# A change to a kernel

A Trainium2 kernel in Tile. Each change is traced through the code before it is run; then its result is given, and at the end why.

## The kernel

This version passes the check below. Parts that the changes do not touch are left out, as marked.

~~~python
from contextlib import ExitStack
from functools import partial
import concourse.bass as bass
import concourse.tile as tile
from concourse import mybir
from concourse._compat import with_exitstack
from concourse.masks import make_identity
F32 = mybir.dt.float32
BF16 = mybir.dt.bfloat16
I32 = mybir.dt.int32
AF = mybir.ActivationFunctionType
ALU = mybir.AluOpType
AX = mybir.AxisListType
PSUM = bass.MemoryType.PSUM
DRAM = bass.MemoryType.DRAM
P = 128
EPS = 1e-5
@with_exitstack
def gnn_then_moe(
    ctx: ExitStack,
    tc: tile.TileContext,
    x: bass.AP,
# ... lines 23 to 30 left out
):
    nc = tc.nc
    N, D = x.shape
    NE = src.shape[0]
    E = wr.shape[1]
    KD = D // P
    WROW = wcat.shape[1]
    H = (WROW - 2 * KD - D) * P // (KD * P + D + 1)
    HC = H // P
    NT = -(-N // P)
    NPAD = NT * P
    LASTROWS = N - (NT - 1) * P
    GT = 7
    NG = NT // GT
    assert NT % GT == 0
    FULL = NE // P
    REST = NE - FULL * P
    NCH = FULL + (1 if REST else 0)
    CE = 14
    HALF = CE // 2
    BE = CE * P
    NBE = -(-NE // BE)
    LASTE = NE - (NBE - 1) * BE
    LASTC = -(-LASTE // P)
    NCOL = NBE * CE
    assert NBE <= P
    WIN = P
    NOWHERE = -1000000
    GC = 32
    LO = 64
    NHI = NPAD // LO
    NCP = -(-NCH // GC) * GC
    MW = D + 4
    NMSG = 28
    LEAD = 12
    TB = 256
    SB = TB // P
    NB = (2 * N + E * (TB - 1)) // TB
    GS = (6, 8, 8, 8, 7, 5, 3, 2, 2)
    assert sum(GS) == NT
    GMAX = max(GS)
    STEPN = BE * N / NE
    STEPN = int(STEPN * 16) / 16
    SLACK = 48.0
    CLOSE = []
    for t in range(NT):
        CLOSE.append(min(NBE - 1, max(0, -int(-((t + 1) * P + SLACK) // STEPN) - 1)))
    CLOSE[NT - 1] = NBE - 1
    for t in range(NT):
        for b in range(CLOSE[t] + 1, NBE):
            assert STEPN * b - SLACK >= (t + 1) * P or t == NT - 1
    SEGN, OVER = 1024, 256
    RING = SEGN + OVER
    NSEG = max(1, -(-(NPAD - OVER) // SEGN))
    def seg(b):
        return min(NSEG - 1, int(max(0.0, STEPN * b - SLACK) // SEGN))
    for t in range(NT):
        assert 0 <= t * P - SEGN * seg(CLOSE[t]) <= RING - P
    STEPS = []
    for g in range(len(GS) - 1):
        n = P * sum(GS[: g + 1])
        full = max(0, (2 * n - E * TB // 2 + TB // 4) // TB) if n > 8 * P else 0
        STEPS.append(full - sum(STEPS))
    n = P * sum(GS[:-1])
    SURE = min(sum(STEPS), max(0, (2 * n - E * (TB - 1)) // TB))
    STEPS.append(NB - SURE)
    LIKELY = -(-(2 * N + E * TB // 2) // TB) + 2 - sum(STEPS[:-1])
    PARTS = (LIKELY, 3, STEPS[-1] - LIKELY - 3)
    assert min(PARTS) > 0
    MMAX = max(STEPS)
    CAPR = -(-N // TB) * TB + TB
    BLANK = E * CAPR
    GONE = BLANK + TB
    NXS = GONE + 2 * P
    XW = D + 4
    OW2 = KD * H
    OB1 = OW2 + HC * D
    OG = OB1 + HC
    OB = OG + KD
    OB2 = OB + KD
    assert WROW == OB2 + D
    dram = ctx.enter_context(tc.tile_pool(name="dram", bufs=1, space=DRAM))
    const = ctx.enter_context(tc.tile_pool(name="const", bufs=1))
    route = ctx.enter_context(tc.tile_pool(name="route", bufs=1))
    ytab = dram.tile([NPAD, D], F32, name="ytab")
    stray = dram.tile([NPAD + P, MW], F32, name="stray")
    strayT = dram.tile([P, KD + 1, NPAD], F32, name="strayT")
    xs = dram.tile([NXS, XW], F32, name="xs")
    wr_sb = const.tile([P, KD, E], F32, name="wr_sb")
    gw_sb = const.tile([P, KD, D], F32, name="gw_sb")
    gb_sb = const.tile([P, D], F32, name="gb_sb")
    br_sb = const.tile([P, E], F32, name="br_sb")
    split = LASTROWS // 32 * 32
    edges = ctx.enter_context(tc.tile_pool(name="edges", bufs=1))
    srcT = edges.tile([P, NCOL], I32, name="srcT")
    relT = edges.tile([P, NCOL], F32, name="relT")
    win_i = edges.tile([1, NBE], I32, name="win_i")
    iota_w = edges.tile([P, WIN], F32, name="iota_w")
    def rsqrt(pool, v, n, tag, eps=None):
        if eps is not None:
            w = pool.tile([P, n], F32, tag=tag + "_w", name=tag + "_w")
            nc.vector.tensor_scalar(w, v, eps, None, op0=ALU.add)
            v = w
        half = pool.tile([P, n], I32, tag=tag + "_i", name=tag + "_i")
        nc.vector.tensor_scalar(half, v.bitcast(I32), 1, None, op0=ALU.logical_shift_right)
        guess = pool.tile([P, n], I32, tag=tag + "_g", name=tag + "_g")
        nc.vector.tensor_scalar(guess, half, -1.0, 1597463007.0, op0=ALU.mult, op1=ALU.add)
        y = guess.bitcast(F32)
        a = pool.tile([P, n], F32, tag=tag + "_a", name=tag + "_a")
        r = pool.tile([P, n], F32, tag=tag + "_r", name=tag + "_r")
        hv = pool.tile([P, n], F32, tag=tag + "_h", name=tag + "_h")
        nc.vector.tensor_scalar(hv, v, -0.5, None, op0=ALU.mult)
        for _ in range(3):
            if n == 1:
                nc.vector.scalar_tensor_tensor(a, y, hv, y, op0=ALU.mult, op1=ALU.mult)
            else:
                nc.vector.tensor_tensor(a, y, y, ALU.mult)
                nc.vector.tensor_tensor(a, a, hv, ALU.mult)
            nc.vector.scalar_tensor_tensor(r, a, 1.5, y, op0=ALU.add, op1=ALU.mult)
            y = r
        return r
    early_stack = ExitStack()
    early = early_stack.enter_context(tc.tile_pool(name="early", bufs=1))
    xres = early.tile([P, NT, D], F32, name="xres")
    dst_f = early.tile([NBE, BE], F32, name="dst_f")
    inside = early.tile([NBE, BE], F32, name="inside")
    flag_i = early.tile([1, 1], I32, name="flag_i")
    starts = list(range(0, NCP, GC))
    with tc.manual_schedule(), tc.tile_pool(
        name="hl", bufs=1
    ) as hl, tc.tile_pool(
        name="rows", bufs=1
    ) as rows, tc.tile_pool(
        name="s1o", bufs=2
    ) as s1o, tc.tile_pool(
        name="rowsp", bufs=2, space=PSUM
    ) as rowsp, tc.tile_pool(
        name="s1h", bufs=1, space=PSUM
    ) as s1h:
        flat = hl.tile([P, NCP], I32, name="src_flat")
        lo = hl.tile([P, NCP], BF16, name="src_lo")
        hi = hl.tile([P, NCP], BF16, name="src_hi")
        iota_lo = hl.tile([P, LO, GC], BF16, name="iota_lo")
        iota_hi = hl.tile([P, NHI, GC], BF16, name="iota_hi")
        in_rows = {n: rows.tile([NBE, BE], I32, name=f"{n}_rows") for n in ("src", "dst")}
        zeros = const.tile([P, SB * XW], F32, name="zeros")
# ... lines 177 to 203 left out
        for r0, r1 in ((0, split), (split, LASTROWS)):
            nc.sync.dma_start(
                xres[r0:r1, NT - 1, :], x[(NT - 1) * P + r0 : (NT - 1) * P + r1, :]
            )
        nc.sync.dma_start(gw_sb, gnn_w.rearrange("(k p) d -> p k d", p=P))
        nc.sync.dma_start(wr_sb, wr.rearrange("(k p) e -> p k e", p=P))
        nc.sync.dma_start(
            gb_sb, bass.AP(tensor=gnn_b.tensor, offset=gnn_b.offset, ap=[[0, P], [1, D]])
        )
        nc.sync.dma_start(
            br_sb, bass.AP(tensor=br.tensor, offset=br.offset, ap=[[0, P], [1, E]])
        )
        nc.sync.dma_start(
            xs[BLANK : BLANK + TB, :].rearrange("(p s) d -> p (s d)", p=P), zeros
        )
        sflat = strayT.rearrange("p k n -> p (k n)")
        whole = (KD + 1) * NPAD // 512 * 512
        nc.sync.dma_start(
            sflat[:, :whole].rearrange("p (a c) -> p a c", c=512),
            zeros[:, None, :512].to_broadcast([P, whole // 512, 512]),
        )
        if whole < (KD + 1) * NPAD:
            nc.sync.dma_start(sflat[:, whole:], zeros[:, : (KD + 1) * NPAD - whole])
        def steps_of(v, pattern, base=0, by=0):
            nc.gpsimd.iota(v, pattern=pattern, base=base, channel_multiplier=by,
                           allow_small_or_imprecise_dtypes=True)
        steps_of(iota_hi, [[1, NHI], [0, GC]])
        steps_of(iota_lo, [[1, LO], [0, GC]])
        ident = const.tile([P, P], F32, name="ident")
        make_identity(nc, ident)
        pcol = const.tile([P, 1], F32, name="pcol")
        steps_of(pcol, [[0, 1]], 0, 1)
        s_f = rows.tile([NBE, BE], F32, name="s_f")
        nc.gpsimd.tensor_copy(s_f, in_rows["src"])
        nc.gpsimd.tensor_copy(dst_f, in_rows["dst"])
        steps_of(iota_w, [[1, WIN]])
        pick = []
        for q in range(4):
            v = hl.tile([P, P], F32, name=f"pick{q}")
            nc.gpsimd.memset(v, 0.0)
            up = q // 2 * LO
            nc.gpsimd.tensor_copy(
                v[:, up : up + LO], ident.rearrange("p (v h) -> p h v", h=2)[:, q % 2, :]
            )
            pick.append(v)
        after = const.tile([P, P], F32, name="after")
        nc.gpsimd.memset(after, 1.0)
        nc.gpsimd.affine_select(
            out=after, in_=after, compare_op=ALU.is_gt, fill=0.0, base=0,
            pattern=[[1, P]], channel_multiplier=-1,
        )
        ones = const.tile([P, P], F32, name="ones")
        nc.gpsimd.memset(ones, 1.0)
        tok1 = const.tile([P, NT], F32, name="tok1")
        steps_of(tok1, [[P, NT]], 1, 1)
        order = const.tile([P, E], F32, name="order")
        steps_of(order, [[-1, E]], E)
        first_row = const.tile([P, E], F32, name="first_row")
        steps_of(first_row, [[CAPR, E]])
        step_no = const.tile([P, MMAX], F32, name="step_no")
        steps_of(step_no, [[1, MMAX]])
        for op, by, to in ((ALU.bitwise_and, LO - 1, lo), (ALU.logical_shift_right, 6, hi)):
            part = rows.tile([P, NCP], I32, tag="part", name="part")
            nc.vector.tensor_scalar(part, flat, by, None, op0=op)
            nc.vector.tensor_copy(to, part)
        hist = s1h.tile([P, 2 * NHI], F32, name="hist")
        chunks = iter(starts)
        HC2 = GC // 2
        def counts(m):
            for _, c0 in zip(range(m), chunks):
                oh_hi = s1o.tile([P, NHI, GC], BF16, tag="oh_hi", name="oh_hi")
                nc.vector.tensor_tensor(
                    oh_hi, iota_hi,
                    hi[:, None, c0 : c0 + GC].to_broadcast([P, NHI, GC]), ALU.is_equal,
                )
                oh_lo = s1o.tile([P, LO, GC], BF16, tag="oh_lo", name="oh_lo")
                nc.vector.tensor_tensor(
                    oh_lo, iota_lo,
                    lo[:, None, c0 : c0 + GC].to_broadcast([P, LO, GC]), ALU.is_equal,
                )
                by_lo = oh_lo.rearrange("p v (h c) -> p c (v h)", h=2)
                by_hi = oh_hi.rearrange("p v (h c) -> p c (v h)", h=2)
                for c in range(HC2):
                    nc.tensor.matmul(
                        hist, by_lo[:, c, :], by_hi[:, c, :],
                        start=(c0 + c == 0), stop=(c0 == starts[-1] and c == HC2 - 1),
                    )
        sums = rows.tile([P, NT], F32, name="sums")
        mean_n = rows.tile([P, NT], F32, name="mean_n")
        sqs = rows.tile([P, NT], F32, name="sqs")
        junk = rows.tile([P, D], F32, name="junk")
        srcP = srcT.rearrange("p (b j) -> p j b", j=CE)
        relP = relT.rearrange("p (b j) -> p j b", j=CE)
        def turn(v, to):
            for j0 in range(0, CE, 4):
                m = min(4, CE - j0)
                pt = rowsp.tile([P, 4, P], F32, tag="ptE", name="ptE")
                for j in range(j0, j0 + m):
                    nc.tensor.transpose(
                        pt[:, j - j0, :NBE], v[:, j * P : (j + 1) * P], ident[:NBE, :NBE]
                    )
                nc.scalar.copy(to[:, j0 : j0 + m, :], pt[:, :m, :NBE])
        counts(7)
        late = rows.tile([NBE, 1], F32, name="late")
        nc.vector.tensor_scalar(
            late, pcol[:NBE], STEPN, -SLACK, op0=ALU.mult, op1=ALU.add
        )
        base = rows.tile([NBE, 1], F32, name="base")
        nc.vector.memset(base, 0.0)
        for s in range(1, NSEG):
            nc.vector.scalar_tensor_tensor(
                base, late, float(SEGN * s), base, op0=ALU.is_ge, op1=ALU.add
            )
        nc.vector.tensor_scalar(base, base, float(SEGN), None, op0=ALU.mult)
        top = rows.tile([NBE, 1], F32, name="top")
        nc.vector.tensor_scalar(
            top, base, float(RING - WIN), float(NPAD - WIN), op0=ALU.add, op1=ALU.min
        )
        w_f = rows.tile([NBE, 1], F32, name="w_f")
        nc.vector.tensor_tensor(w_f, dst_f[:, 0:1], top, ALU.min)
        nc.vector.tensor_tensor(w_f, w_f, base, ALU.max)
        rel = rows.tile([NBE, BE], F32, name="rel")
        nc.vector.tensor_scalar(
            rel, dst_f, late, -100000.0, op0=ALU.is_lt, op1=ALU.mult
        )
        nc.vector.scalar_tensor_tensor(
            rel, rel, w_f, dst_f, op0=ALU.subtract, op1=ALU.add
        )
        win_f = rows.tile([NBE, 1], F32, name="win_f")
        nc.vector.tensor_tensor(win_f, w_f, base, ALU.subtract)
        for t in range(NT):
            nc.scalar.activation(junk, xres[:, t, :], AF.Identity,
                                 accum_out=sums[:, t : t + 1])
        counts(7)
        turn(s_f, srcP)
        turn(rel, relP)
        nc.vector.tensor_scalar(mean_n, sums, -1.0 / D, None, op0=ALU.mult)
        for t in range(NT):
            nc.scalar.activation(junk, xres[:, t, :], AF.Square, bias=mean_n[:, t : t + 1],
                                 accum_out=sqs[:, t : t + 1])
        counts(len(starts) - 15)
        nc.vector.tensor_scalar(sqs, sqs, 1.0 / D, None, op0=ALU.mult)
        rs0 = rsqrt(rows, sqs, NT, "rs0", EPS)
        counts(len(starts))
        hs = rows.tile([P, 2 * NHI], F32, name="hs")
        nc.vector.tensor_copy(hs, hist)
        parts4 = hs.rearrange("p (t q) -> p q t", q=4)
        pdeg = rowsp.tile([P, NT], F32, tag="ptE", name="pdeg")
        for q in range(4):
            nc.tensor.matmul(pdeg, pick[q], parts4[:, q, :], start=(q == 0), stop=(q == 3))
        deg = rows.tile([P, NT], F32, name="deg")
        nc.vector.tensor_scalar(deg, pdeg, 1.0, None, op0=ALU.max)
        scale0 = rsqrt(rows, deg, NT, "ns")
        nc.vector.tensor_tensor(scale0, scale0, rs0, ALU.mult)
        shift0 = rows.tile([P, NT], F32, name="shift0")
        nc.vector.tensor_tensor(shift0, mean_n, scale0, ALU.mult)
        for g in range(NG):
            for t in range(g * GT, (g + 1) * GT):
                if t % GT == 6:
                    nc.gpsimd.tensor_scalar(
                        xres[:, t, :], xres[:, t, :], scale0[:, t : t + 1],
                        shift0[:, t : t + 1], op0=ALU.mult, op1=ALU.add,
                    )
                elif t % GT < 4:
# ... lines 368 to 370 left out
                    )
                else:
                    nc.scalar.activation(xres[:, t, :], xres[:, t, :], AF.Identity,
                                         bias=shift0[:, t : t + 1], scale=scale0[:, t : t + 1])
            nc.sync.dma_start(
                ytab[g * GT * P : (g + 1) * GT * P, :].rearrange("(t p) d -> p t d", p=P),
                xres[:, g * GT : (g + 1) * GT, :],
            )
        wrow = rowsp.tile([1, P], F32, tag="wrow", bufs=1, name="wrow")
        nc.tensor.transpose(wrow[:, :NBE], win_f, ident[:NBE, :NBE])
        nc.vector.tensor_copy(win_i, wrow[:, :NBE])
        within = rows.tile([NBE, 1], F32, name="within")
        nc.vector.tensor_scalar(
            inside, rel, 0.0, float(WIN - 1), op0=ALU.max, op1=ALU.min
        )
        nc.vector.scalar_tensor_tensor(
            inside, inside, 0.0, rel, op0=ALU.add, op1=ALU.is_equal, accum_out=within,
        )
        total = rowsp.tile([P, 1], F32, tag="total", bufs=1, name="total")
        nc.tensor.matmul(total, ones[:NBE, :], within, start=True, stop=True)
        flag_f = rows.tile([1, 1], F32, name="flag_f")
        nc.vector.tensor_scalar(
            flag_f, total[0:1, :], -1.0, float(NE), op0=ALU.mult, op1=ALU.add
        )
        nc.vector.tensor_copy(flag_i, flag_f)
        dump_xs = const.tile([P, 2], F32, name="dump_xs")
        dump_out = const.tile([P, 2], F32, name="dump_out")
        valid = const.tile([P, 1], F32, name="valid")
        for s in range(2):
            nc.vector.tensor_scalar(
                dump_xs[:, s : s + 1], pcol, float(GONE + s * P), None, op0=ALU.add
            )
            nc.vector.tensor_scalar(
                dump_out[:, s : s + 1], pcol, float(N + 1 + s * P), None, op0=ALU.add
            )
        nc.vector.tensor_scalar(valid, pcol, float(LASTROWS), None, op0=ALU.is_lt)
    n_stray = nc.values_load(flag_i[0:1, 0:1], min_val=0, max_val=NCOL * P)
    with tc.If(n_stray > 0):
        with tc.tile_pool(name="sl", bufs=1) as sl, tc.tile_pool(
            name="slp", bufs=1, space=PSUM
        ) as slp:
            before = sl.tile([P, P], F32, name="before")
            nc.gpsimd.memset(before, 1.0)
            nc.gpsimd.affine_select(
                out=before, in_=before, compare_op=ALU.is_gt, fill=0.0, base=0,
                pattern=[[-1, P]], channel_multiplier=1,
            )
            dump = sl.tile([P, 1], F32, name="dump")
            nc.vector.tensor_scalar(dump, pcol, float(NPAD), None, op0=ALU.add)
            flats = stray.rearrange("(p r) c -> p (r c)", p=P)
            width = (NPAD + P) // P * MW
            for c0 in range(0, width, SB * XW):
                c1 = min(width, c0 + SB * XW)
                nc.sync.dma_start(flats[:, c0:c1], zeros[:, : c1 - c0])
            mine = sl.tile([P, NCOL], F32, name="mine")
            m3 = mine.rearrange("p (b j) -> p b j", j=CE)
            nc.vector.tensor_scalar(
                inside, inside, -1.0, 1.0, op0=ALU.mult, op1=ALU.add
            )
            nc.vector.scalar_tensor_tensor(
                dst_f, dst_f, 1.0, inside, op0=ALU.add, op1=ALU.mult
            )
            nc.vector.tensor_scalar(
                dst_f, dst_f, -1.0, -1.0, op0=ALU.add, op1=ALU.max
            )
            for j in range(CE):
                ptm = slp.tile([P, P], F32, tag="ptm", name="ptm")
                nc.tensor.transpose(
                    ptm[:, :NBE], dst_f[:, j * P : (j + 1) * P], ident[:NBE, :NBE]
                )
                nc.vector.tensor_copy(m3[:, :, j], ptm[:, :NBE])
            whole_row = sl.tile([P, MW], F32, name="whole_row")
            nc.vector.memset(whole_row[:, D:], 1.0)
            with tc.For_i(0, NCOL, 1) as c:
                scol = sl.tile([P, 1], I32, name="scol")
                nc.vector.tensor_copy(scol, srcT[:, bass.ds(c, 1)])
                dcol = sl.tile([P, 1], F32, name="dcol")
                nc.vector.tensor_copy(dcol, mine[:, bass.ds(c, 1)])
                raw = sl.tile([P, D], F32, name="raw")
# ... lines 450 to 454 left out
                dT = slp.tile([P, P], F32, name="dT")
                nc.tensor.transpose(dT, dcol.to_broadcast([P, P]), ident)
                same = sl.tile([P, P], F32, name="same")
# ... lines 458 to 460 left out
                earlier = sl.tile([P, P], F32, name="earlier")
                dup = sl.tile([P, 1], F32, name="dup")
# ... lines 463 to 466 left out
                first = sl.tile([P, 1], F32, name="first")
                nc.vector.tensor_scalar(first, dup, 0.0, None, op0=ALU.is_equal)
                keep = sl.tile([P, 1], F32, name="keep")
# ... lines 470 to 472 left out
                to = sl.tile([P, 1], F32, name="to")
                nc.vector.tensor_tensor(to, dcol, dump, ALU.subtract)
                nc.vector.tensor_tensor(to, to, keep, ALU.mult)
                to_i = sl.tile([P, 1], I32, name="to_i")
                nc.vector.tensor_tensor(to_i, to, dump, ALU.add)
                ps = slp.tile([P, MW], F32, name="ps")
                nc.tensor.matmul(ps, same, whole_row, start=True, stop=True)
                sums = sl.tile([P, MW], F32, name="sums")
# ... lines 481 to 486 left out
            for t in range(NT):
                back = sl.tile([P, MW], F32, tag="back", name="back")
                nc.sync.dma_start(back, stray[t * P : (t + 1) * P, :])
                ptb = slp.tile([P, KD + 1, P], F32, tag="ptb", name="ptb")
# ... lines 491 to 495 left out
                turned = sl.tile([P, KD + 1, P], F32, tag="turned", name="turned")
# ... lines 497 to 499 left out
    ringp = ctx.enter_context(tc.tile_pool(name="ring", bufs=2))
    msgp = ctx.enter_context(tc.tile_pool(name="msg", bufs=1))
    selp = ctx.enter_context(tc.tile_pool(name="sel", bufs=3))
    s3 = ctx.enter_context(tc.tile_pool(name="s3", bufs=2))
    r = ctx.enter_context(tc.tile_pool(name="r", bufs=1))
    wgt = ctx.enter_context(tc.tile_pool(name="wgt", bufs=2))
    fin = ctx.enter_context(tc.tile_pool(name="fin", bufs=2))
    fw = ctx.enter_context(tc.tile_pool(name="fw", bufs=2))
    fh = ctx.enter_context(tc.tile_pool(name="fh", bufs=1))
    mps = ctx.enter_context(tc.tile_pool(name="mps", bufs=2, space=PSUM))
    misc = ctx.enter_context(tc.tile_pool(name="misc", bufs=2, space=PSUM))
    ftp = ctx.enter_context(tc.tile_pool(name="ftp", bufs=1, space=PSUM))
    fhp = ctx.enter_context(tc.tile_pool(name="fhp", bufs=2, space=PSUM))
    fyp = ctx.enter_context(tc.tile_pool(name="fyp", bufs=1, space=PSUM))
# ... lines 514 to 519 left out
    cnt = [route.tile([P, E], F32, name=f"cnt{i}") for i in range(2)]
    gone_to = [route.tile([P, E], F32, name=f"gone_to{i}") for i in range(2)]
    left_i = route.tile([1, 1], I32, name="left_i")
    nc.vector.memset(cnt[0], 0.0)
    nc.vector.memset(gone_to[0], 0.0)
    msg = [msgp.tile([P, MW], F32, name=f"msg{i}") for i in range(NMSG)]
# ... lines 526 to 529 left out
    side = []
    batches = []
    def register(engine, ap, top):
        _, (v,) = nc.values_load_multi_w_load_instructions(
            ap, engines=(engine,), min_val=0, max_val=top,
            skip_runtime_bounds_check_because="made from counts that stay in range",
            bass_reorder=False,
        )
        return v
    def psum():
        return misc.tile([P, 512], F32, tag="misc", name="misc")
    ring = {}
    def open_segment(s):
        v = ring[s] = ringp.tile([P, KD + 1, RING], F32, tag="ring", name="ring")
        n0 = SEGN * s + (OVER if s else 0)
        n1 = min(NPAD, SEGN * s + RING)
        nc.sync.dma_start(v[:, :, n0 - SEGN * s : n1 - SEGN * s], strayT[:, :, n0:n1])
    def finish(b, pm):
        s = seg(b)
        ag = s3.tile([P, D + 1], F32, tag="ag", name="ag")
        nc.scalar.copy(ag, pm)
        if b and seg(b - 1) < s:
            nc.vector.tensor_copy(ring[s][:, :, :OVER], ring[s - 1][:, :, SEGN:])
        yield 0.0, 1
        pt = psum()[:, : (KD + 1) * P].rearrange("p (k q) -> p k q", q=P)
        for k in range(KD):
            nc.tensor.transpose(pt[:, k, :], ag[:, k * P : (k + 1) * P], ident)
        nc.tensor.matmul(
            pt[:, KD, :], ag[:, D : D + 1].to_broadcast([P, P]), ident,
            start=True, stop=True,
        )
        w = register(mybir.EngineType.DVE, win_i[0:1, b : b + 1], RING - WIN)
        nc.vector.tensor_tensor(
            ring[s][:, :, bass.ds(w, WIN)], ring[s][:, :, bass.ds(w, WIN)], pt, ALU.add
        )
        for t in range(NT):
            if CLOSE[t] == b:
                side.append([now[0] + 1, 1, tile_sums(t, ring[s], t * P - SEGN * s)])
        yield 0.7, 1
    place = {}
    for g, n in enumerate(GS):
        for i in range(n):
            place[sum(GS[:g]) + i] = (g, i)
    held = {}
    routed = [0]
    x_of = {}
    def fetch_x(t):
        x_t = x_of[t] = s3.tile([P, D], F32, tag="x_t", name="x_t", bufs=3)
        if t < NT - 1:
            nc.scalar.dma_start(x_t, x[t * P : (t + 1) * P, :])
        else:
            nc.vector.memset(x_t, 0.0)
            for r0, r1 in ((0, split), (split, LASTROWS)):
                nc.scalar.dma_start(x_t[r0:r1, :], x[t * P + r0 : t * P + r1, :])
    def tile_sums(t, sums, c0):
        g, i = place[t]
        if i == 0:
            held[g] = (
                s3.tile([P, GMAX, D], F32, tag="x2", name="x2"),
                s3.tile([P, GMAX, 2], F32, tag="mv1", name="mv1"),
            )
        x2, mv1 = held[g]
        x_t = x_of.pop(t)
        pw = psum()
        for k in range(KD):
            nc.tensor.matmul(
                pw[:, :D], sums[:, k, c0 : c0 + P], gw_sb[:, k, :],
                start=(k == 0), stop=(k == KD - 1),
            )
        nc.tensor.matmul(
            pw[:, D : D + 1], sums[0:1, KD, c0 : c0 + P], ones[0:1, 0:1],
            start=True, stop=True,
        )
        deg = s3.tile([P, 1], F32, tag="deg", name="deg")
        nc.vector.tensor_scalar(deg, pw[:, D : D + 1], 1.0, None, op0=ALU.max)
        nd = rsqrt(s3, deg, 1, "nd")
        h = s3.tile([P, D], F32, tag="h", name="h")
        nc.vector.scalar_tensor_tensor(
            h, pw[:, :D], nd, gb_sb, op0=ALU.mult, op1=ALU.add
        )
        nc.vector.scalar_tensor_tensor(
            x2[:, i, :], h, 0.0, x_t, op0=ALU.max, op1=ALU.add
        )
        st = s3.tile([P, 6], F32, tag="bnst", name="bnst")
        nc.vector.bn_stats(st, x2[:, i, :])
        nc.vector.bn_aggr(mv1[:, i, :], st)
        if t < NT - 1:
            parts = ((0, P),)
        else:
            parts = ((0, split), (split, LASTROWS))
        for r0, r1 in parts:
            d = nc.sync.dma_start(out[t * P + r0 : t * P + r1, :], x2[r0:r1, i, :])
            for o in adds:
                tc.declare_no_dep(d.ins, o.ins, reason="rows of other tokens")
            bases.append(d)
        yield 1.1, 1
        if i == GS[g] - 1:
            side.append([now[0] + 2, 2, route_group(g, t + 1 - GS[g], x2, mv1)])
    def running(bufs, first, n):
        a, d, i = first, 1, 0
        while d < n:
            b = bufs[i % 2]
            nc.vector.tensor_copy(b[:, :d], a[:, :d])
            nc.vector.tensor_tensor(b[:, d:n], a[:, d:n], a[:, : n - d], ALU.add)
            a, d, i = b, 2 * d, i + 1
        return a
    def route_group(g, t0, x2, mv1):
        n = GS[g]
        while routed[0] < g:
            yield 0.0, 1
        last_group = g == len(GS) - 1
        has_last = t0 + n == NT
        rs1 = rsqrt(s3, mv1[:, :n, 1], n, f"l1_{n}", EPS)
        rowt = s3.tile([P, GMAX, XW], F32, tag="rowt", name="rowt")
        mv2 = s3.tile([P, GMAX, 2], F32, tag="mv2", name="mv2")
        logits = r.tile([P, GMAX, E], F32, tag="logits", name="logits")[:, :n, :]
        turned = {}
        for q in range(n + 2):
            if q < n:
                nc.vector.tensor_scalar(
                    rowt[:, q, :D], x2[:, q, :], mv1[:, q, 0:1], rs1[:, q : q + 1],
                    op0=ALU.subtract, op1=ALU.mult,
                )
                st = s3.tile([P, 6], F32, tag="bnst", name="bnst")
                nc.vector.bn_stats(st, rowt[:, q, :D])
                nc.vector.bn_aggr(mv2[:, q, :], st)
            if 0 <= q - 2:
                i = q - 2
                pl = psum()[:, :E]
                for k in range(KD):
                    nc.tensor.matmul(
                        pl, turned[i][:, k, :], wr_sb[:, k, :],
                        start=(k == 0), stop=(k == KD - 1),
                    )
                nc.vector.tensor_tensor(logits[:, i, :], pl, br_sb, ALU.add)
            if 0 <= q - 1 < n:
                i = q - 1
                pt = psum()[:, : KD * P].rearrange("p (k q) -> p k q", q=P)
                for k in range(KD):
                    nc.tensor.transpose(pt[:, k, :], rowt[:, i, k * P : (k + 1) * P], ident)
                turned[i] = s3.tile([P, KD, P], F32, tag="xtT", name="xtT", bufs=3)
                nc.scalar.copy(turned[i], pt)
            yield 0.9, 1
        rs2 = rsqrt(s3, mv2[:, :n, 1], n, f"l2_{n}", EPS)
        shift = s3.tile([P, GMAX], F32, tag="shift", name="shift")[:, :n]
        nc.vector.scalar_tensor_tensor(
            shift, mv2[:, :n, 0], -1.0, rs2, op0=ALU.mult, op1=ALU.mult
        )
        def lane(v):
            return v[:, :, None].to_broadcast([P, n, E])
        def small(name, w):
            return r.tile([P, w], F32, tag=f"{name}{w}", name=name)
        def wide(name, w=n):
            return r.tile([P, w, E], F32, tag=f"{name}{w}", name=name)
        top = small("top", n)
        nc.vector.tensor_reduce(top, logits, AX.X, ALU.max)
        prob = wide("prob")
        nc.vector.tensor_tensor(prob, logits, lane(top), ALU.subtract)
# ... lines 688 to 728 left out
        slot = wide("slot", 2 * n)
# ... lines 730 to 761 left out
        pos_i = s3.tile([P, 2 * GMAX], I32, tag="pos_i", name="pos_i")
        nc.vector.tensor_copy(pos_i[:, : 2 * n], pos)
        def send(s, i):
            j = s * n + i
            sc = nc.gpsimd.indirect_dma_start(
                out=xs,
                out_offset=bass.IndirectOffsetOnAxis(ap=pos_i[:, j : j + 1], axis=0),
                in_=rowt[:, i, :], in_offset=None,
            )
            for o in scatters + reads + fills:
                tc.declare_no_dep(sc.ins, o.ins, reason="rows of other tokens")
            scatters.append(sc)
        fills = []
        if last_group:
# ... lines 776 to 780 left out
            end_i = r.tile([1, E], I32, name="end_i")
# ... lines 782 to 799 left out
        fb_i = r.tile([P, E], I32, tag="fb_i", name="fb_i")
# ... lines 801 to 804 left out
        fb_j = r.tile([P, E], I32, tag="fb_j", name="fb_j")
# ... lines 806 to 818 left out
        at = small("at", E)
# ... lines 820 to 831 left out
        code = s3.tile([P, MMAX], F32, tag="code", name="code", bufs=4)
# ... lines 833 to 841 left out
        some = small("some", m)
# ... lines 843 to 851 left out
        row_i = s3.tile([1, MMAX], I32, tag="row_i", name="row_i", bufs=4)
# ... lines 853 to 857 left out
        wrow_i = s3.tile([1, MMAX], I32, tag="wrow_i", name="wrow_i", bufs=4)
# ... lines 859 to 866 left out
    def expert_steps(todo, forever):
        def load(batch, i):
            g, code, row_i, wrow_i = batch
            rv = register(mybir.EngineType.SP, row_i[0:1, i : i + 1], BLANK)
            xin = fin.tile([P, SB, XW], F32, tag="xin", name="xin")
            reads.append(nc.sync.dma_start(
                xin, xs[bass.ds(rv, TB), :].rearrange("(s p) d -> p s d", p=P)
            ))
            wv = register(mybir.EngineType.SP, wrow_i[0:1, i : i + 1], (E - 1) * P)
            w = wgt.tile([P, WROW], F32, tag="w", name="w")
            nc.sync.dma_start(w, wcat[bass.ds(wv, P), :])
            return w, xin, code[:, i : i + 1]
        def turn_in(step):
            w, xin, code = step
            pt = ftp.tile([P, KD, TB], F32, tag="ptf", name="ptf")
# ... lines 882 to 886 left out
            to = fin.tile([P, SB], F32, tag="to", name="to")
# ... lines 888 to 890 left out
            to_i = fin.tile([P, SB], I32, tag="to_i", name="to_i")
# ... lines 892 to 894 left out
            gate = fin.tile([P, SB], F32, tag="gate", name="gate")
            is1 = fin.tile([P, SB], F32, tag="is1", name="is1")
# ... lines 897 to 901 left out
            xeT = fw.tile([P, KD, TB], F32, tag="xeT", name="xeT")
# ... lines 903 to 909 left out
        while True:
# ... lines 911 to 921 left out
            hT = fh.tile([P, HC, TB], F32, tag="hT", name="hT")
            for c0 in range(0, HC, 2):
                ph = fhp.tile([P, 2, TB], F32, tag="ph", name="ph")
# ... lines 925 to 940 left out
            py = fyp.tile([P, SB, D], F32, tag="py", name="py")
# ... lines 942 to 953 left out
            yb = fin.tile([P, SB, D], F32, tag="yb", name="yb", bufs=1)
# ... lines 955 to 957 left out
            yo = fin.tile([P, SB, D], F32, tag="yo", name="yo")
# ... lines 959 to 962 left out
            pair = []
            def add_up(s, yo, to_i, pair):
                ad = nc.gpsimd.indirect_dma_start(
                    out=out, out_offset=bass.IndirectOffsetOnAxis(ap=to_i[:, s : s + 1], axis=0),
                    in_=yo[:, s, :], in_offset=None, compute_op=ALU.add,
                )
                for o in pair:
                    tc.declare_no_dep(ad.ins, o.ins, reason="a token is once in a block")
                pair.append(ad)
                adds.append(ad)
            sums_out.extend(partial(add_up, s, yo, to_i, pair) for s in range(SB))
    now = [0]
    XIN_WAIT = [8]
    CHUNKS = [(b, j) for b in range(NBE) for j in range(CE if b < NBE - 1 else LASTC)]
    NCK = len(CHUNKS)
    first_of = {b: i for i, (b, j) in enumerate(CHUNKS) if j == 0}
    end_of = [first_of[b + 1] if b + 1 < NBE else NCK for b in range(NBE)]
    closing = {b: [t for t in range(NT) if CLOSE[t] == b] for b in range(NBE)}
# ... lines 981 to 983 left out
    QUIET = NCK - 24
    oh_of = {}
    def gather(i):
        b, j = CHUNKS[i]
        c = b * CE + j
        nc.gpsimd.indirect_dma_start(
            out=msg[i % NMSG][:, :D], out_offset=None, in_=ytab,
            in_offset=bass.IndirectOffsetOnAxis(ap=srcT[:, c : c + 1], axis=0),
        )
    def one_hots(b, half):
        n = min(HALF, (CE if b < NBE - 1 else LASTC) - half * HALF)
        if n <= 0:
            return
        c = b * CE + half * HALF
        oh = oh_of[b, half] = selp.tile([P, HALF, WIN], F32, tag="oh", name="oh")
        nc.vector.tensor_tensor(
            oh[:, :n, :], iota_w[:, None, :].to_broadcast([P, n, WIN]),
            relT[:, c : c + n, None].to_broadcast([P, n, WIN]), ALU.is_equal,
        )
    def run_side(limit):
        spent = 0.0
        while spent < limit:
# ... lines 1006 to 1009 left out
            try:
                cost, wait = next(task[2])
                spent += cost
                task[0] = now[0] + wait
            except StopIteration:
                side.remove(task)
    todo = []
    work = expert_steps(todo, True)
    pace = {"at": 0, "credit": 0.0, "rate": 0.0, "idle": True}
    def run_steps(rate):
        pace["credit"] = min(pace["credit"] + rate, 2.0)
        while pace["credit"] > 0 and pace["at"] <= now[0]:
            took = next(work)
            pace["idle"] = took is None
            if took is None:
                pace["credit"] = 0.0
                return
            pace["credit"] -= took[0]
            pace["at"] = now[0] + took[1]
    open_segment(0)
    if NSEG > 1:
# ... lines 1031 to 1035 left out
    for i, (b, j) in enumerate(CHUNKS):
        now[0] = i
        if i + LEAD < NCK:
            gather(i + LEAD)
            if rows_out:
                rows_out.pop(0)()
            elif sums_out:
                sums_out.pop(0)()
        else:
            pool_stack.close()
            for one in rows_out + sums_out:
                one()
            rows_out.clear()
            sums_out.clear()
        if j == 0:
            pm = mps.tile([P, D + 1], F32, tag="pm", name="pm")
            for t in closing[b]:
                fetch_x(t)
        half = j // HALF
        nc.tensor.matmul(
            pm, oh_of[b, half][:, j % HALF, :], msg[i % NMSG][:, : D + 1],
            start=(j == 0), stop=(i + 1 == end_of[b]),
        )
        if j % HALF == 0:
            nb, nh = (b, 1) if half == 0 else (b + 1, 0)
            if nb < NBE:
                one_hots(nb, nh)
        if i + 1 == end_of[b]:
            side.append([i + 1, 0, finish(b, pm)])
            if b + 1 < NBE and seg(b + 1) > seg(b) and seg(b + 1) + 1 < NSEG:
                later.append((i + CE, seg(b + 1) + 1))
        if later and later[0][0] <= i:
            open_segment(later.pop(0)[1])
        run_side(1.2)
        if batches:
            batch = batches.pop(0)
            g = batch[0]
            assert g < len(GS) - 1
            todo.extend((batch, n) for n in range(STEPS[g]))
            pace["rate"] = min(1.3, 15.5 * len(todo) / max(20, expect[g + 1] - i))
        if i < QUIET:
            run_steps(pace["rate"])
    pool_stack.close()
    XIN_WAIT[0] = 2
    final = None
    while side or todo or batches or not pace["idle"]:
        now[0] += 1
        run_side(1.2)
        if batches:
            batch = batches.pop(0)
            if batch[0] == len(GS) - 1:
                final = batch
                todo.extend((batch, n) for n in range(PARTS[0]))
# ... lines 1089 to 1094 left out
        sums_out.clear()
    def last_steps(first, m):
        rest = [(final, n) for n in range(first, first + m)]
        for _ in expert_steps(rest, False):
            for one in sums_out:
                one()
            sums_out.clear()
        for one in sums_out:
            one()
        sums_out.clear()
    n_left = nc.values_load(left_i[0:1, 0:1], min_val=0, max_val=NB)
    with tc.If(n_left > PARTS[0]):
        last_steps(PARTS[0], PARTS[1])
        with tc.If(n_left > PARTS[0] + PARTS[1]):
            last_steps(PARTS[0] + PARTS[1], PARTS[2])
def _per_partition(a, np):
    e, n = a.shape
    return a.reshape(e, n // P, P).transpose(0, 2, 1)
def kernel(**inputs):
# ... lines 1114 to 1118 left out
    E, D, H = w1.shape
# ... lines 1120 to 1142 left out
    for name, a in feeds.items():
        a = np.ascontiguousarray(a)
        arrays[f"in_{name}"] = a
        args.append(
            nc.dram_tensor(f"in_{name}", a.shape, mybir.dt.from_np(a.dtype), kind="ExternalInput").ap()
        )
    n, d = inp["x"].shape
    args.append(nc.dram_tensor("out_x", (n + 2 * P, d), F32, kind="ExternalOutput").ap())
# ... lines 1151 to 1155 left out
~~~

## The check

Each version is built for the chip and then run in the instruction-level simulator with its race detector on. The run must end, and the outputs must be finite and agree with the reference within bounds. A version can fail by a data race, a semaphore race, a deadlock, NaN or inf, wrong values, a read of memory that it has not written, or a refusal by the build. The simulator fills memory that was never written with NaN and refuses most reads of bytes that still belong to an earlier tile. Tile gives a tile its slot at its first write; tiles of one tag take their slots in the order in which the code first writes them, while other ready work may be reordered; a deadlock over slots is found when the kernel is built. The race detector takes semaphore waits and drains, with what follows from them, as order. Queue order serves between TensorE's matmuls and transposes, except in the row-tile case below; on another engine it does not order a compute instruction's write after an earlier compute instruction's read, whatever the distance. It also counts as data races, when nothing orders them, two engines on one PSUM bank and 32-partition quadrant, reads included; two matmuls from different row tiles of one tiling mode into one bank and quadrant; and two Pool instructions in which different Q7 cores both read or both write the same 16 partitions, the cores being counted from each operand's start partition. A wait on an engine's compute instruction covers its earlier compute instructions. Most reads of SBUF or PSUM bytes last written under another tensor's name are refused, padding included.

## Change 1, to the kernel above

~~~diff
--- before.py
+++ after.py
@@ -57,8 +57,8 @@
     WIN = P
     NOWHERE = -1000000
     GC = 32
-    LO = 64
-    NHI = NPAD // LO
+    LO = P
+    NHI = NT
     NCP = -(-NCH // GC) * GC
     MW = D + 4
     NMSG = 28
@@ -237,15 +237,6 @@
         nc.gpsimd.tensor_copy(s_f, in_rows["src"])
         nc.gpsimd.tensor_copy(dst_f, in_rows["dst"])
         steps_of(iota_w, [[1, WIN]])
-        pick = []
-        for q in range(4):
-            v = hl.tile([P, P], F32, name=f"pick{q}")
-            nc.gpsimd.memset(v, 0.0)
-            up = q // 2 * LO
-            nc.gpsimd.tensor_copy(
-                v[:, up : up + LO], ident.rearrange("p (v h) -> p h v", h=2)[:, q % 2, :]
-            )
-            pick.append(v)
         after = const.tile([P, P], F32, name="after")
         nc.gpsimd.memset(after, 1.0)
         nc.gpsimd.affine_select(
@@ -262,13 +253,12 @@
         steps_of(first_row, [[CAPR, E]])
         step_no = const.tile([P, MMAX], F32, name="step_no")
         steps_of(step_no, [[1, MMAX]])
-        for op, by, to in ((ALU.bitwise_and, LO - 1, lo), (ALU.logical_shift_right, 6, hi)):
+        for op, by, to in ((ALU.bitwise_and, LO - 1, lo), (ALU.logical_shift_right, 7, hi)):
             part = rows.tile([P, NCP], I32, tag="part", name="part")
             nc.vector.tensor_scalar(part, flat, by, None, op0=op)
             nc.vector.tensor_copy(to, part)
-        hist = s1h.tile([P, 2 * NHI], F32, name="hist")
+        hist = s1h.tile([P, NT], F32, name="hist")
         chunks = iter(starts)
-        HC2 = GC // 2
         def counts(m):
             for _, c0 in zip(range(m), chunks):
                 oh_hi = s1o.tile([P, NHI, GC], BF16, tag="oh_hi", name="oh_hi")
@@ -281,12 +271,11 @@
                     oh_lo, iota_lo,
                     lo[:, None, c0 : c0 + GC].to_broadcast([P, LO, GC]), ALU.is_equal,
                 )
-                by_lo = oh_lo.rearrange("p v (h c) -> p c (v h)", h=2)
-                by_hi = oh_hi.rearrange("p v (h c) -> p c (v h)", h=2)
-                for c in range(HC2):
+                n = min(GC, NCH - c0)
+                for c in range(n):
                     nc.tensor.matmul(
-                        hist, by_lo[:, c, :], by_hi[:, c, :],
-                        start=(c0 + c == 0), stop=(c0 == starts[-1] and c == HC2 - 1),
+                        hist, oh_lo[:, :, c], oh_hi[:, :, c],
+                        start=(c0 + c == 0), stop=(c0 + c == NCH - 1),
                     )
         sums = rows.tile([P, NT], F32, name="sums")
         mean_n = rows.tile([P, NT], F32, name="mean_n")
@@ -341,18 +330,40 @@
         for t in range(NT):
             nc.scalar.activation(junk, xres[:, t, :], AF.Square, bias=mean_n[:, t : t + 1],
                                  accum_out=sqs[:, t : t + 1])
+        wrow = rowsp.tile([1, P], F32, tag="wrow", bufs=1, name="wrow")
+        nc.tensor.transpose(wrow[:, :NBE], win_f, ident[:NBE, :NBE])
+        nc.vector.tensor_copy(win_i, wrow[:, :NBE])
+        within = rows.tile([NBE, 1], F32, name="within")
+        nc.vector.tensor_scalar(
+            inside, rel, 0.0, float(WIN - 1), op0=ALU.max, op1=ALU.min
+        )
+        nc.vector.scalar_tensor_tensor(
+            inside, inside, 0.0, rel, op0=ALU.add, op1=ALU.is_equal, accum_out=within,
+        )
+        total = rowsp.tile([P, 1], F32, tag="total", bufs=1, name="total")
+        nc.tensor.matmul(total, ones[:NBE, :], within, start=True, stop=True)
+        flag_f = rows.tile([1, 1], F32, name="flag_f")
+        nc.vector.tensor_scalar(
+            flag_f, total[0:1, :], -1.0, float(NE), op0=ALU.mult, op1=ALU.add
+        )
+        nc.vector.tensor_copy(flag_i, flag_f)
         counts(len(starts) - 15)
         nc.vector.tensor_scalar(sqs, sqs, 1.0 / D, None, op0=ALU.mult)
         rs0 = rsqrt(rows, sqs, NT, "rs0", EPS)
+        dump_xs = const.tile([P, 2], F32, name="dump_xs")
+        dump_out = const.tile([P, 2], F32, name="dump_out")
+        valid = const.tile([P, 1], F32, name="valid")
+        for s in range(2):
+            nc.vector.tensor_scalar(
+                dump_xs[:, s : s + 1], pcol, float(GONE + s * P), None, op0=ALU.add
+            )
+            nc.vector.tensor_scalar(
+                dump_out[:, s : s + 1], pcol, float(N + 1 + s * P), None, op0=ALU.add
+            )
+        nc.vector.tensor_scalar(valid, pcol, float(LASTROWS), None, op0=ALU.is_lt)
         counts(len(starts))
-        hs = rows.tile([P, 2 * NHI], F32, name="hs")
-        nc.vector.tensor_copy(hs, hist)
-        parts4 = hs.rearrange("p (t q) -> p q t", q=4)
-        pdeg = rowsp.tile([P, NT], F32, tag="ptE", name="pdeg")
-        for q in range(4):
-            nc.tensor.matmul(pdeg, pick[q], parts4[:, q, :], start=(q == 0), stop=(q == 3))
         deg = rows.tile([P, NT], F32, name="deg")
-        nc.vector.tensor_scalar(deg, pdeg, 1.0, None, op0=ALU.max)
+        nc.vector.tensor_scalar(deg, hist, 1.0, None, op0=ALU.max)
         scale0 = rsqrt(rows, deg, NT, "ns")
         nc.vector.tensor_tensor(scale0, scale0, rs0, ALU.mult)
         shift0 = rows.tile([P, NT], F32, name="shift0")
@@ -376,34 +387,6 @@
                 ytab[g * GT * P : (g + 1) * GT * P, :].rearrange("(t p) d -> p t d", p=P),
                 xres[:, g * GT : (g + 1) * GT, :],
             )
-        wrow = rowsp.tile([1, P], F32, tag="wrow", bufs=1, name="wrow")
-        nc.tensor.transpose(wrow[:, :NBE], win_f, ident[:NBE, :NBE])
-        nc.vector.tensor_copy(win_i, wrow[:, :NBE])
-        within = rows.tile([NBE, 1], F32, name="within")
-        nc.vector.tensor_scalar(
-            inside, rel, 0.0, float(WIN - 1), op0=ALU.max, op1=ALU.min
-        )
-        nc.vector.scalar_tensor_tensor(
-            inside, inside, 0.0, rel, op0=ALU.add, op1=ALU.is_equal, accum_out=within,
-        )
-        total = rowsp.tile([P, 1], F32, tag="total", bufs=1, name="total")
-        nc.tensor.matmul(total, ones[:NBE, :], within, start=True, stop=True)
-        flag_f = rows.tile([1, 1], F32, name="flag_f")
-        nc.vector.tensor_scalar(
-            flag_f, total[0:1, :], -1.0, float(NE), op0=ALU.mult, op1=ALU.add
-        )
-        nc.vector.tensor_copy(flag_i, flag_f)
-        dump_xs = const.tile([P, 2], F32, name="dump_xs")
-        dump_out = const.tile([P, 2], F32, name="dump_out")
-        valid = const.tile([P, 1], F32, name="valid")
-        for s in range(2):
-            nc.vector.tensor_scalar(
-                dump_xs[:, s : s + 1], pcol, float(GONE + s * P), None, op0=ALU.add
-            )
-            nc.vector.tensor_scalar(
-                dump_out[:, s : s + 1], pcol, float(N + 1 + s * P), None, op0=ALU.add
-            )
-        nc.vector.tensor_scalar(valid, pcol, float(LASTROWS), None, op0=ALU.is_lt)
     n_stray = nc.values_load(flag_i[0:1, 0:1], min_val=0, max_val=NCOL * P)
     with tc.If(n_stray > 0):
         with tc.tile_pool(name="sl", bufs=1) as sl, tc.tile_pool(
@@ -574,22 +557,18 @@
     routed = [0]
     x_of = {}
     def fetch_x(t):
-        x_t = x_of[t] = s3.tile([P, D], F32, tag="x_t", name="x_t", bufs=3)
+        v = x_of[t] = s3.tile([P, D], F32, tag="x2", name="x2", bufs=17)
         if t < NT - 1:
-            nc.scalar.dma_start(x_t, x[t * P : (t + 1) * P, :])
+            nc.sync.dma_start(v, x[t * P : (t + 1) * P, :])
         else:
-            nc.vector.memset(x_t, 0.0)
+            nc.vector.memset(v, 0.0)
             for r0, r1 in ((0, split), (split, LASTROWS)):
-                nc.scalar.dma_start(x_t[r0:r1, :], x[t * P + r0 : t * P + r1, :])
+                nc.sync.dma_start(v[r0:r1, :], x[t * P + r0 : t * P + r1, :])
     def tile_sums(t, sums, c0):
         g, i = place[t]
         if i == 0:
-            held[g] = (
-                s3.tile([P, GMAX, D], F32, tag="x2", name="x2"),
-                s3.tile([P, GMAX, 2], F32, tag="mv1", name="mv1"),
-            )
-        x2, mv1 = held[g]
-        x_t = x_of.pop(t)
+            held[g] = s3.tile([P, GMAX, 2], F32, tag="mv1", name="mv1")
+        x2, mv1 = x_of[t], held[g]
         pw = psum()
         for k in range(KD):
             nc.tensor.matmul(
@@ -608,23 +587,23 @@
             h, pw[:, :D], nd, gb_sb, op0=ALU.mult, op1=ALU.add
         )
         nc.vector.scalar_tensor_tensor(
-            x2[:, i, :], h, 0.0, x_t, op0=ALU.max, op1=ALU.add
+            x2, h, 0.0, x2, op0=ALU.max, op1=ALU.add
         )
         st = s3.tile([P, 6], F32, tag="bnst", name="bnst")
-        nc.vector.bn_stats(st, x2[:, i, :])
+        nc.vector.bn_stats(st, x2)
         nc.vector.bn_aggr(mv1[:, i, :], st)
         if t < NT - 1:
             parts = ((0, P),)
         else:
             parts = ((0, split), (split, LASTROWS))
         for r0, r1 in parts:
-            d = nc.sync.dma_start(out[t * P + r0 : t * P + r1, :], x2[r0:r1, i, :])
+            d = nc.sync.dma_start(out[t * P + r0 : t * P + r1, :], x2[r0:r1, :])
             for o in adds:
                 tc.declare_no_dep(d.ins, o.ins, reason="rows of other tokens")
             bases.append(d)
         yield 1.1, 1
         if i == GS[g] - 1:
-            side.append([now[0] + 2, 2, route_group(g, t + 1 - GS[g], x2, mv1)])
+            side.append([now[0] + 2, 2, route_group(g, t + 1 - GS[g], mv1)])
     def running(bufs, first, n):
         a, d, i = first, 1, 0
         while d < n:
@@ -633,7 +612,7 @@
             nc.vector.tensor_tensor(b[:, d:n], a[:, d:n], a[:, : n - d], ALU.add)
             a, d, i = b, 2 * d, i + 1
         return a
-    def route_group(g, t0, x2, mv1):
+    def route_group(g, t0, mv1):
         n = GS[g]
         while routed[0] < g:
             yield 0.0, 1
@@ -647,7 +626,7 @@
         for q in range(n + 2):
             if q < n:
                 nc.vector.tensor_scalar(
-                    rowt[:, q, :D], x2[:, q, :], mv1[:, q, 0:1], rs1[:, q : q + 1],
+                    rowt[:, q, :D], x_of[t0 + q], mv1[:, q, 0:1], rs1[:, q : q + 1],
                     op0=ALU.subtract, op1=ALU.mult,
                 )
                 st = s3.tile([P, 6], F32, tag="bnst", name="bnst")
@@ -1049,7 +1028,7 @@
             sums_out.clear()
         if j == 0:
             pm = mps.tile([P, D + 1], F32, tag="pm", name="pm")
-            for t in closing[b]:
+            for t in sum((closing.get(v, []) for v in ((0, 1, 2) if b == 0 else (b + 2,))), []):
                 fetch_x(t)
         half = j // HALF
         nc.tensor.matmul(
~~~

### Trace

1. The hunks, in order.
- `LO = P`, `NHI = NT`: `iota_lo` and `oh_lo` become [128, 128, 32] bf16, `iota_hi` and `oh_hi` become [128, NT, 32].
- The `pick` tiles go, with four GpSimd memsets and four copies.
- The shift becomes 7, and `hist` in `s1h` (PSUM) becomes [P, NT].
- `counts` issues one matmul per chunk column, `n = min(GC, NCH - c0)`, with a new `stop`.
- The `wrow`, `within`, `total`, `flag_i` block moves ahead of `counts(len(starts) - 15)`.
- The `dump_xs`, `dump_out`, `valid` block moves up. `hs` and `pdeg` go, and `deg` reads `hist`.
- The old copies of both blocks are removed.
- `fetch_x` allocates tag `x2`, [P, D], `bufs=17`, loaded by `nc.sync`.
- `tile_sums` updates `x2` in place and keeps `x_of[t]`.
- `route_group` reads `x_of[t0 + q]`.
- The main loop fetches the tiles that close two batches ahead.

2. Histogram values. `sum(GS)` gives NT = 49 and NPAD = 6272. `lo = src & 127` runs 0..127 and `hi = src >> 7` runs 0..48 for real edges, all exact in bf16. The matmul gives `hist[v, t]` as the sum over partitions of `oh_lo[p, v, c] * oh_hi[p, t, c]`, the count of node 128t + v. That is the layout of `xres[:, t, :]` and of the old `pdeg`. Is the padding of `flat` still excluded? Its fill is in lines left out, and is not guessed. By arithmetic, a fill of `NOWHERE` shifted logically by 7 is about 3.4e7, and the first pad value that the old split rejected (6272, `hi` = 98) gives `hi` = 49, also unmatched. A pad rejected under the old split stays rejected.

3. Accumulation flags. Trip `c0 = 0, c = 0` has `start`. A middle trip such as `c0 = 224` has neither flag. On the last, `c0 = NCP - 32` is below NCH because NCP rounds NCH up by less than 32, so `n >= 1` and `c0 + c == NCH - 1` is reached once. The calls 7, 7, `len - 15`, `len` drain `chunks`; `zip` draws from `range(m)` first, so no chunk is lost. The Trainium skill, "PSUM — Partial Sum Buffer", states that a `first_mm` clears the written bits of its whole bank. The moved `total` matmul and `wrow` transpose now run while the `hist` group is open. Do they share its bank? They belong to `rowsp` with their own tags, and PSUM tiles are padded to a bank each. The count is `ptE` 2, `wrow` 1, `total` 1, `hist` 1, so 5 of 8. The group survives.

4. Matmul operands. `oh_lo[:, :, c]` is [128, 128] with a column step of 32 elements, and `oh_hi[:, :, c]` is [128, 49] with step 32. The Trainium skill, "TensorE: Matmul & The Clock Gate", gives the fast weight load a column step range up to 1,024, and 32 lies inside. The output is 49 fp32 columns, 196 bytes of one bank. `deg` is a VectorE op with a single PSUM input, read after the last matmul through Tile's wait on `hist`. The removed `hs` and `pdeg` carried that same dependency.

5. First-phase space, per partition. `iota_lo` 4096 → 8192, `iota_hi` 6272 → 3136, `oh_lo` 2 × 4096 → 2 × 8192, `oh_hi` 2 × 6272 → 2 × 3136, `pick` −2048, `hs` −784. Net growth is 4096 − 3136 + 8192 − 6272 − 2048 − 784 = 48 bytes. No sum is needed.

6. Moved blocks. `win_f`, `rel`, `ones`, `ident` and `pcol` are all written above the new position. `rel` is only read by `turn` and by the two `inside` ops. `inside` is written by the first op before the second reads it, and `within` comes from `accum_out`. The VectorE neighbours are `mean_n` before and the one-hot builds after, on other tiles. Removing the `pick` work from GpSimd leaves `steps_of(iota_w)` next to the memset of `after`. These are two tiles, each starting at partition 0, so each core keeps its own partitions.

7. Fetch coverage. At `b = 0` the keys 0, 1, 2 are fetched, at `b = 1` key 3, at the last useful batch `NBE - 3` key `NBE - 1`, and later keys give `[]`. Every tile is fetched once. `CLOSE` does not decrease, so fetches run in ascending t. `tile_sums(t)` is queued by `finish(CLOSE[t])`, at least two batches later except for keys 0 and 1, which are filled at i = 0. `x_of[t]` exists at every use. `sum(..., [])` concatenates lists and leaves `closing` unchanged.

8. Bytes of `x2`. Tiles below 48 are written whole by the DMA. Tile 48 is zeroed by `memset` and then partly loaded. The in-place op has `h` and `x2` in SBUF, both from partition 0, with output identical to the second input. The `out` DMA, `bn_stats` and `route_group` read it afterwards under the same tile name. Values equal the old `relu(h) + x_t`. With D = 256 (MW = 260 must fit one bank in `ps`), the old slots were 2 × 8 KiB + 3 × 1 KiB = 19 KiB and the new are 17 KiB, so space falls.

9. Slot count of tag `x2`. Tile t takes the slot of tile t − 17, released after that tile's `out` DMA and its read in `route_group`. Could the write of t be traced before that read? Groups start at 0, 6, 14, 22, 30, 37, 42, 45, 47. Tile 6 is read at q = 0 of group 1, queued after tile 13 closes. Its slot passes to tile 23, fetched two batches before tile 23 closes. The gap is 10 tiles less two batches. Tile 13 is read at q = 7 and passes to tile 30, a gap of 17 tiles. Tile 0 is read after tile 5 and passes to tile 17.

10. Tiles per batch. This is STEPN / 128 = 14·N/NE. N and NE are not printed. `counts(len(starts) - 15)` suggests at least 15 groups, so NCH exceeds 448 and NE exceeds 57,344. With N ≤ 6272, STEPN is at most about 196, or 1.53 tiles per batch. The 10-tile gap then spans at least 6 batches, 4 after the lead, which is 56 chunk steps. `route_group` starts about 6 steps after the close and needs 8 yields of cost 0.9 to read all its tiles. The remaining delay is `while routed[0] < g` and the choice inside `run_side`, both decided in lines left out. The old code bounded the same lag: its two `x2` slots needed group g read before group g + 2 began, about 8 tiles after. At the tail, tile 48 reuses the slot of tile 31, read once tile 36 closes, 12 tiles earlier. The margin holds on the printed numbers.

11. The sync queue. The fetch now sits among the `out` stores, `xin` and `w` loads and `open_segment`. A fetch that waits for a slot waits on readers traced earlier, by step 10. The `out` store of tile t − 17 stands earlier on the same queue, and Tile waits on its completion before reuse rather than on issue order. No cycle appears.

12. Weighing. No step reaches a fault. The riskiest new access is the DMA of `fetch_x` into a reused `x2` slot, closed by `bufs=17` against a group of at most 8 plus a lead of about 3 tiles. A slot deadlock from unseen scheduling ranks first among the remaining risks, and a build refusal second. The version is expected to pass.

Verdict before the run: it passes the check (chance of passing: 80 in 100).

### Result

The version passed the check. It also gave the right result on a Trainium2 chip.

## Why change 1 passed

A near version deadlocked:

~~~text
DeadlockException: Deadlock detected!
Tile x2_11838 (needed by I-11840, InstDMACopy from kernel.py::567) is waiting for a slot of tag 'x2' (without tag= or offset=, a tile's tag is its name) of pool 's3' (bufs=2); all of that tag's slots are held by x2_10446, x2_11474.
If the tiles on a line above must be live at the same time, raise bufs= for their tag or give some of them another tag.
  line 1133, in kernel: with tile.TileContext(nc) as tc:
~~~

From that version to this one (the hunks that bear on the fault; 4 others are left out):

~~~diff
--- before.py
+++ after.py
@@ -556,21 +556,18 @@
     held = {}
     routed = [0]
+    x_of = {}
     def fetch_x(t):
+        v = x_of[t] = s3.tile([P, D], F32, tag="x2", name="x2", bufs=17)
+        if t < NT - 1:
+            nc.sync.dma_start(v, x[t * P : (t + 1) * P, :])
+        else:
+            nc.vector.memset(v, 0.0)
+            for r0, r1 in ((0, split), (split, LASTROWS)):
+                nc.sync.dma_start(v[r0:r1, :], x[t * P + r0 : t * P + r1, :])
+    def tile_sums(t, sums, c0):
         g, i = place[t]
         if i == 0:
-            held[g] = (
-                s3.tile([P, GMAX, D], F32, tag="x2", name="x2"),
-                s3.tile([P, GMAX, 2], F32, tag="mv1", name="mv1"),
-            )
-        x2 = held[g][0]
-        if t < NT - 1:
-            nc.sync.dma_start(x2[:, i, :], x[t * P : (t + 1) * P, :])
-        else:
-            nc.vector.memset(x2[:, i, :], 0.0)
-            for r0, r1 in ((0, split), (split, LASTROWS)):
-                nc.sync.dma_start(x2[r0:r1, i, :], x[t * P + r0 : t * P + r1, :])
-    def tile_sums(t, sums, c0):
-        g, i = place[t]
-        x2, mv1 = held[g]
+            held[g] = s3.tile([P, GMAX, 2], F32, tag="mv1", name="mv1")
+        x2, mv1 = x_of[t], held[g]
         pw = psum()
         for k in range(KD):
@@ -630,5 +627,5 @@
             if q < n:
                 nc.vector.tensor_scalar(
-                    rowt[:, q, :D], x2[:, q, :], mv1[:, q, 0:1], rs1[:, q : q + 1],
+                    rowt[:, q, :D], x_of[t0 + q], mv1[:, q, 0:1], rs1[:, q : q + 1],
                     op0=ALU.subtract, op1=ALU.mult,
                 )
~~~

The weakest place is `fetch_x`. Its DMA is now the first write of tag `x2`, issued at the start of batch `CLOSE[t] - 2`, about three batches before `tile_sums(t)`. A slot returns only after `route_group` has read the tile.

In the near version one `[P, GMAX, D]` tile served a whole group, with the pool's `bufs=2`. The first fetch of group g + 2 needed the slot of group g. That tile lies `GS[g + 1] + 1` tiles past the close of group g: 9, 9, 9, 8, 6, 4, 3, less the lead. The message shows this case: the DMA I-11840 into x2_11838 waits while x2_10446 and x2_11474 hold both slots. The stuck group is likely a short late one; the message names neither the group nor the rest of the cycle. The rule comes from the message: tiles of one tag that are live together need a slot each. The build gave no program.

The starting kernel also had two group slots, but first wrote them in `tile_sums`, with no lead.

The line that holds is `s3.tile([P, D], F32, tag="x2", name="x2", bufs=17)`, read as `x_of[t0 + q]`. Tile t then needs only the slot of tile t − 17, and the smallest gap is 10 tiles (tile 23 after tile 13 closes), with no narrowing at the tail.

The trace in hindsight. Steps 9 and 10 decided it.

Step 10, "4 after the lead, which is 56 chunk steps", is false: the fetch opens batch `CLOSE[t] - 2` and routing follows the end of a batch, so 6 − 3 = 3 batches remain, 42 steps. "About 8 tiles after" fails at the tail, where the gaps are 6, 4, 3. On step 10's bound of 1.53 tiles per batch, step 12's "lead of about 3 tiles" could be up to about 4.6.

Step 8's D = 256 is right, but `ps` also admits 128 and 384; the eight PSUM banks exclude 384, and the slice `zeros[:, None, :512]` of a tile `SB * XW` wide excludes 128. Step 10's bound on NE was a guess, and steps 2 and 10 rested on left-out lines. The result settles the slot deadlock, the build and the padding of `flat` for these inputs.

To carry over. When a prefetch becomes the first write of a tag whose slots are freed by a late reader, count for every group, the short last ones included, how many tiles are live from the fetch to that reader, and compare with `bufs`. Measure the lead from the start of the fetching batch to the end of the closing one.
